# A change to a kernel

A Trainium2 kernel in raw Bass. Each change is traced through the code before it is run; then its result is given, and at the end why.

## The inputs

From the reference program:

~~~python
kernel_name = 'mk_macaron_d4_jaxref_r8_9ecdd6'
~~~

The reference program's inputs, by name, type and shape:

~~~text
L0_attn_x: float32 [4, 512, 128]
L0_attn_wq: float32 [128, 128]
L0_attn_bq: float32 [128]
L0_attn_wu: float32 [128, 128]
L0_attn_bu: float32 [128]
L0_ffn_router_w: float32 [128, 8]
L0_ffn_w0_kernel: float32 [8, 128, 688]
L0_ffn_w1_kernel: float32 [8, 128, 688]
L0_ffn_wo_kernel: float32 [8, 688, 128]
L1_attn_attention_mask: int32 [4, 512]
L1_attn_Wk: float32 [128, 128]
L1_attn_bk: float32 [128]
L1_attn_Wka: float32 [128, 128]
L1_attn_bka: float32 [128]
L1_attn_Wv: float32 [128, 128]
L1_attn_bv: float32 [128]
L1_attn_gamma: float32 [128]
L1_attn_beta: float32 [128]
L1_ffn_w1_w: float32 [512, 128]
L1_ffn_w1_s: float32 [512]
L1_ffn_w2_w: float32 [512, 128]
L1_ffn_w2_s: float32 [512]
L1_ffn_h1_w: float32 [512, 512]
L1_ffn_h1_s: float32 [512]
L1_ffn_h2_w: float32 [512, 512]
L1_ffn_h2_s: float32 [512]
L1_ffn_w3_w: float32 [128, 512]
L1_ffn_w3_s: float32 [128]
L2_attn_Wq: float32 [128, 128]
L2_attn_bq: float32 [128]
L2_attn_Wk: float32 [128, 128]
L2_attn_bk: float32 [128]
L2_attn_Wv: float32 [128, 128]
L2_attn_bv: float32 [128]
L2_attn_Wo: float32 [128, 128]
L2_attn_bo: float32 [128]
L2_ffn_Wr: float32 [128, 8]
L2_ffn_br: float32 [8]
L2_ffn_W_up: float32 [4, 128, 341]
L2_ffn_b_up: float32 [4, 341]
L2_ffn_W_down: float32 [8, 341, 128]
L2_ffn_b_down: float32 [8, 128]
L3_attn_w_q: float32 [128, 128]
L3_attn_w_k: float32 [128, 128]
L3_attn_w_v: float32 [128, 128]
L3_attn_w_o: float32 [128, 128]
L3_ffn_Wr: float32 [128, 8]
L3_ffn_br: float32 [8]
L3_ffn_W1: float32 [8, 128, 512]
L3_ffn_b1: float32 [8, 512]
L3_ffn_W2: float32 [8, 512, 256]
L3_ffn_b2: float32 [8, 256]
L3_ffn_W3: float32 [8, 256, 128]
L3_ffn_b3: float32 [8, 128]
~~~

## The kernel

This version passes the check below. Parts that the changes do not touch are left out, as marked.

~~~python
from contextlib import ExitStack
import numpy as np
import concourse.bass as bass
from concourse import mybir
ALU = mybir.AluOpType
ACT = mybir.ActivationFunctionType
F32 = mybir.dt.float32
BF16 = mybir.dt.bfloat16
F32R = mybir.dt.float32r
I32 = mybir.dt.int32
U32 = mybir.dt.uint32
X = mybir.AxisListType.X
EPS = 1e-5
NT = 16
# ... lines 15 to 22 left out
        self.sem, self.n, self.value, self.counted = sem, 0, {}, False
    def tick(self, *key):
        self.n += 1
        self.value[key] = self.n
        return self.sem, 1
# ... lines 28 to 31 left out
    def at(self, *key):
        return self.sem, self.value[key] if self.counted else 1
    def now(self):
        return self.sem, self.n
# ... lines 36 to 38 left out
    def wait_ge(self, sem, value):
        if value and self.passed.get(sem.name, 0) < value:
            self.passed[sem.name] = value
            self.e.wait_ge(sem, value)
# ... lines 43 to 62 left out
def build(nc, ins, out):
    ctx = ExitStack()
    with ctx:
        signals = []
        def signal(name):
            signals.append(Signal(ctx.enter_context(nc.semaphore(name))))
# ... lines 69 to 71 left out
        bank = [wide[i // 2][:, i % 2 * 512:i % 2 * 512 + 512] for i in range(8)]
# ... lines 73 to 85 left out
        def take(name, n, dt=F32):
            size = -(-n * (2 if dt == BF16 else 4) // 64) * 64
            a = nc.sbuf_base
            for lo, hi in sorted(mem["used"]):
                if a < hi and a + size > lo:
                    a = hi
            assert a + size <= nc.sbuf_top, (name, n, a + size, nc.sbuf_top)
            mem["n"] += 1
            mem["used"].append((a, a + size))
            return nc.alloc_sbuf_tensor_at(f"{name}{mem['n']}", [128, n], dt, offset=a)[:, :]
# ... lines 96 to 103 left out
        def cF(name):
            a, b = CF_AT[name]
            return cf[:, a:b]
# ... lines 107 to 110 left out
        identb, tri, onesb = cB("ident"), cB("tri"), cB("ones")
        te3 = lambda z: z.rearrange("p (t e) -> p t e", e=8)
# ... lines 113 to 118 left out
        step, steppool = signal("dve_step"), signal("pool_step")
# ... lines 120 to 124 left out
        w_hi, w_set, w_lo, x_hi, x_set, x_lo = (signal(n) for n in ("w_hi", "w_set", "w_lo", "x_hi", "x_set", "x_lo"))
        mask_set, rank, slot_set, one_hot, dispatched = (signal(n) for n in ("mask_set", "rank", "slot_set", "one_hot", "dispatched"))
        up_done, gelu_set, down_done, y_done = (signal(n) for n in ("up_done", "gelu_set", "down_done", "y_done"))
        def transpose(e, o, i):
            p = i.shape[0]
            return e.transpose(o, i, ident[0:p, 0:p] if i.dtype == F32 else identb[0:p, 0:p])
# ... lines 131 to 278 left out
        def pre_l0(m):
# ... lines 280 to 283 left out
            hi, lo = XNr[1 - m % 2], XTr[1 - m % 2]
# ... lines 285 to 292 left out
        def l0_ffn(n, pre, prepare):
# ... lines 294 to 304 left out
            ex, tmp, diff, rest, q1, pos = (te3(take(s, 128)) for s in ("ex", "tmp", "diff", "rest", "q1_", "pos"))
            mx, vm = take("mx", 16), take("vm", 16)
            cnt = take("cnt", 64).rearrange("p (g e) -> p g e", e=8)
# ... lines 308 to 524 left out
            def dve(q):
                e = q.e
                t3 = lambda p: p[:, 0:128].rearrange("p (t e) -> p t e", e=8)
                def chain(a):
                    a.then_inc(*step.tick())
                    q.wait_ge(*step.now())
                def first_largest(v, mask, number, *shifted):
                    chain(e.tensor_reduce(mx, v, X, ALU.max))
                    e.tensor_tensor(diff, v, bc8(mx), ALU.subtract).then_inc(*step.tick(*shifted))
# ... lines 534 to 536 left out
                    e.tensor_tensor(mask, tmp, bc8(vm), ALU.is_equal).then_inc(*mask_set.tick(n, number))
# ... lines 538 to 547 left out
                q.wait_ge(*rank.at(n, "count"))
# ... lines 549 to 554 left out
                e.tensor_tensor(pos, q1, tmp, ALU.add).then_inc(*slot_set.tick(n))
                def one(t):
                    q.wait_ge(*slot_set.at(n))
                    q.wait_ge(*x_lo.at(n, 3))
                    e.tensor_tensor(d[t].rearrange("p (e c) -> p e c", e=8), iota[:, 1:65].unsqueeze(1).to_broadcast([128, 8, 64]),
                                    pos[:, t, :].unsqueeze(2).to_broadcast([128, 8, 64]), ALU.is_equal).then_inc(*one_hot.tick(n, t))
# ... lines 561 to 564 left out
                q.wait_ge(*w_lo.at(n, "pad"))
                e.scalar_tensor_tensor(G[:, :, 0:8], ex, 0.5, bc8(mx), ALU.mult, ALU.mult).then_inc(*gates_set.tick(n, "tokens"))
                def product(i, f):
# ... lines 568 to 570 left out
                    e.tensor_tensor(v, v, up_bank(i, f)[1] if f < 5 else up_bank(i, f)[0][64:112, :], ALU.mult).then_inc(*mul_set.tick(n, i, f))
                def low(i, f):
                    fn, r = L0T[f][1], ring(i, f)
                    q.wait_ge(*hid_hi.at(n, i, f))
                    e.tensor_tensor(hid[1][r][0:fn, :], qr[(6 * i + f) % 4][0:fn, :], hid[0][r][0:fn, :].bitcast(F32),
                                    ALU.subtract).then_inc(*hid_set.tick(n, i, f))
# ... lines 577 to 582 left out
                def weigh(k, r, p):
# ... lines 584 to 588 left out
                    e.tensor_tensor(eoq[r].rearrange("p (g n) -> p g n", g=4), p.rearrange("p (g n) -> p g n", g=4),
                                    gs[:, 4 * r:4 * r + 4, k:k + 1].to_broadcast([128, 4, 128]), ALU.mult).then_inc(*gates_set.tick(n, k, r))
                def eo_low(k, r):
                    q.wait_ge(*eo_hi.at(n, k, r))
                    e.tensor_tensor(eo[:, k, 4 * r:4 * r + 4, 1, :], eoq[r].rearrange("p (g n) -> p g n", g=4),
                                    eo[:, k, 4 * r:4 * r + 4, 0, :].bitcast(F32), ALU.subtract).then_inc(*eo_lo.tick(n, k, r))
# ... lines 595 to 630 left out
            def pool(q):
                e = q.e
                def split_in(i, k):
                    w, low = w_in[i % 3][k]
                    q.wait_ge(*w_hi.at(n, i, k))
                    e.tensor_tensor(low, w, wh[i % 2][k].bitcast(F32), ALU.subtract).then_inc(*w_lo.tick(n, i, k))
                def split_out(i):
# ... lines 638 to 640 left out
                    e.tensor_tensor(low[0:48, 640:], w[0:48, 640:], woh[i % 2][0:48, 640:].bitcast(F32),
                                    ALU.subtract).then_inc(*w_lo.tick(n, i, "out"))
# ... lines 643 to 649 left out
                e.memset(G[:, :, 8:32], 0.0).then_inc(*w_lo.tick(n, "pad"))
# ... lines 651 to 705 left out
        def pre_l1(m):
# ... lines 707 to 709 left out
            raw = {s: both[s][0] for s in size}
            W = {s: (take(s + "h", size[s], F32R), both[s][1]) for s in size}
            v4 = lambda z: z.rearrange("p (k n) -> p k n", k=4)
            def sp(q):
                e = q.e
                for s in ("w1", "w2"):
                    e.dma_start(raw[s], ins[s + "T"]).then_inc(*pre_in[m % 2].land(m))
                for s in ("h1", "h2"):
                    e.dma_start(v4(raw[s]), ins[s + "T"].rearrange("(k p) n -> p k n", p=128)).then_inc(*pre_in[m % 2].land(m))
# ... lines 719 to 722 left out
            def act(q):
                q.wait_ge(*pre_in[m % 2].at(m))
                for s in raw:
                    q.e.copy(W[s][0], raw[s]).then_inc(*w_hi.tick(m, s))
            def dve(q):
                q.wait_ge(*pre_in[m % 2].at(m))
                for s in raw:
                    q.wait_ge(*w_hi.at(m, s))
                    q.e.tensor_tensor(W[s][1], raw[s], W[s][0].bitcast(F32), ALU.subtract).then_inc(*w_set.tick(m, s))
            return Pre(sp, (v4(w3), sc, s3, W), act=act, dve=dve)
        def l1_ffn(n, pre, prepare):
# ... lines 734 to 740 left out
            tmp = take("tmp", 512)
# ... lines 742 to 794 left out
            def act(q):
                e = q.e
                def halve_x(c):
                    if c >= 2:
                        q.wait_ge(*l1_b.at(n, c - 2, 3))
                    e.copy(xx[c % 2][0], xT[:, c * 512:(c + 1) * 512]).then_inc(*x_hi.tick(n, c))
# ... lines 801 to 810 left out
                def up(c):
                    for f in range(4):
# ... lines 813 to 817 left out
                        e.copy(h[:, f * 512:(f + 1) * 512], t).then_inc(*l1_h_hi.tick(n, c, f))
                    if c + 1 < CHUNKS:
                        halve_x(c + 1)
                def h1(c):
                    for f in range(4):
# ... lines 823 to 827 left out
                        e.copy(g[:, f * 512:(f + 1) * 512], t).then_inc(*l1_g_hi.tick(n, c, f))
# ... lines 829 to 845 left out
            def dve(q):
                e = q.e
                def halve_x(c):
                    q.wait_ge(*x_hi.at(n, c))
                    e.tensor_tensor(xx[c % 2][1], xT[:, c * 512:(c + 1) * 512], xx[c % 2][0].bitcast(F32), ALU.subtract).then_inc(*x_set.tick(n, c))
                def lower(i, f, t, done):
                    s = slice(f * 512, (f + 1) * 512)
                    e.tensor_tensor(hr[i][1][:, s], t, hr[i][0][:, s].bitcast(F32), ALU.subtract).then_inc(*done)
                def up(c):
                    for f in range(4):
# ... lines 856 to 858 left out
                        e.scalar_tensor_tensor(t, bank[place["b", c, f]], sc[:, 1, f:f + 1], t, ALU.mult, ALU.mult).then_inc(*l1_q.tick(n, "b", c, f))
# ... lines 860 to 868 left out
                def down(c):
                    for j in range(4):
# ... lines 871 to 873 left out
                        e.scalar_tensor_tensor(y, bank[place["down", c, j]][:, 0:128], 0.5, s3, ALU.mult, ALU.mult).then_inc(*step.tick(n, "down", c, j))
# ... lines 875 to 905 left out
        def pre_l1_attn(m):
# ... lines 907 to 933 left out
            def turn_dve(q, c):
                q.wait_ge(*w4_turn.at(c))
                q.e.tensor_scalar(xT[:, c * 512:(c + 1) * 512], bank[place["x", c]], cols[:, 0:1], cols[:, 1:2], ALU.mult,
                                  ALU.add).then_inc(*w4_xt.tick("x", c))
            def project_pe(q, c):
                s = slice(c * 512, (c + 1) * 512)
# ... lines 940 to 948 left out
            def project_act(q, c):
                s = slice(c * 512, (c + 1) * 512)
# ... lines 951 to 960 left out
            def project_pool(q, c):
                s = slice(c * 512, (c + 1) * 512)
                q.wait_ge(*key_set.at("w", c))
                q.e.tensor_tensor(kk[:, s], kw[:, s], keys[c % 2], ALU.mult).then_inc(*kk_set.tick(c))
# ... lines 965 to 970 left out
            def dve(q):
                q.wait_ge(*pre_in[m % 2].at(m))
                q.e.tensor_scalar(cols[:, 3:4], cols[:, 3:4], 128 ** -0.5, None, ALU.mult).then_inc(*step.tick("bias"))
# ... lines 974 to 978 left out
        def l1_attn(n, pre, prepare):
# ... lines 980 to 984 left out
            ones = cF("onesrow")
# ... lines 986 to 1007 left out
            def dve(q):
                e = q.e
                def pool_keys(c):
                    s = slice(c * 512, (c + 1) * 512)
                    q.wait_ge(*key_set.at("w", c))
                    e.tensor_tensor_scan(cum[:, s], ones, kw[:, s], 0.0, ALU.mult, ALU.add).then_inc(*step.tick())
# ... lines 1014 to 1017 left out
                    e.tensor_tensor(kk[:, s], kk[:, s], cum[:, s], ALU.mult).then_inc(*step.tick())
                    q.wait_ge(*step.now())
                    e.tensor_tensor_scan(cum[:, s], ones, kk[:, s], 0.0, ALU.mult, ALU.add).then_inc(*step.tick())
                    q.wait_ge(*step.now())
                    e.tensor_tensor(pr[:, s], cum[:, s], vals[:, s], ALU.mult).then_inc(*pool_set.tick(c))
# ... lines 1023 to 1053 left out
        l2_m_hi, l2_m_lo, l2_y = (signal(n) for n in ("l2_m_hi", "l2_m_lo", "l2_y"))
        found, counted, gate_set = (signal(n) for n in ("found", "counted", "gate_set"))
        l2_add = signal("l2_add")
        def pre_l2(m):
# ... lines 1058 to 1063 left out
            hi, lo = XNr[1 - m % 2], XTr[1 - m % 2]
# ... lines 1065 to 1075 left out
            def early(q, k):
                e = q.e
                q.wait_ge(*pre_in[m % 2].at(m))
                if k == 0:
                    e.tensor_copy(wuh, wu).then_inc(*w_lo.tick(m, "up high"))
                    q.wait_ge(*w_lo.now())
                    e.tensor_tensor(wul, wu, wuh.bitcast(F32), ALU.subtract).then_inc(*w_lo.tick(m, "up"))
                else:
                    r, o = slice(0, 128 if k < 3 else 86), slice((k - 1) * 1024, k * 1024)
                    e.tensor_copy(wdh[r, o], wd[r, o]).then_inc(*w_lo.tick(m, "down high", k))
                    q.wait_ge(*w_lo.now())
                    e.tensor_tensor(wdl[r, o], wd[r, o], wdh[r, o].bitcast(F32), ALU.subtract).then_inc(*w_lo.tick(m, "down", k))
            def halve_act(q, c):
                q.wait_ge(*xt_set.at(m, c))
                q.e.copy(cut(hi, c), cut(XT[m % 2], c)).then_inc(*x_hi.tick(m, c))
            def halve_pool(q, c):
                q.wait_ge(*x_hi.at(m, c))
                q.e.tensor_tensor(cut(lo, c), cut(XT[m % 2], c), cut(hi, c).bitcast(F32), ALU.subtract).then_inc(*x_lo.tick(m, c))
            return Pre(sp, (wrb, bu, (wuh, wul), (wdh, wdl), (hi, lo)), route=wr, early=early, halve_act=halve_act, halve_pool=halve_pool)
        def l2_ffn(n, pre, prepare):
            m = n + 1
# ... lines 1097 to 1137 stand in the diff
                    o, fn = g * FM + L2T[f][0], rows(f)
                    cut = slice(i // 4 * 512, i // 4 * 512 + 512)
                    q.wait_ge(*x_lo.at(n, i // 4))
                    q.wait_ge(*w_lo.at(n, "up"))
                    if k >= 3:
                        q.wait_ge(*gelu_set.at(n, *ups[k - 3]))
                    mm3(e, bank[k % 3][0:fn, :], part(whu, slice(None), slice(o, o + fn)),
                        part(xs, slice(None), cut)).then_inc(*up_done.tick(n, i, f))
                def down(i, j):
                    p = y_bank(i, j // 2)[:, j % 2 * 256:j % 2 * 256 + 256]
                    if j % 2 == 0 and i >= 2:
                        q.wait_ge(*(l2_y.at(n, i - 2, j // 2) if i - 2 < SAVED else l2_add.at(n, i - 2, 1, j + 1)))
                    for f in range(3):
                        fn = rows(f) + (f == 2)
                        o, w = f * 512 + j * 128, f * 1024 + i % 4 * 256
                        q.wait_ge(*l2_m_lo.at(n, i, f))
                        q.wait_ge(*w_lo.at(n, "down", f + 1))
                        a = mm3(e, p, part(hl[i % 3], slice(0, fn), slice(o, o + 128)), part(whd, slice(0, fn), slice(w, w + 256)),
                                start=(f == 0), stop=(f == 2))
                    a.then_inc(*down_done.tick(n, i, j))
# ... lines 1158 to 1163 stand in the diff
                        down(i, k)
                    elif i == 13:
                        for c in range(3):
                            finish_pe(q, m, c, stage, nxt)
                finish_pe(q, m, 3, stage, nxt)
# ... lines 1169 to 1176 stand in the diff
                    if i >= 2:
                        q.wait_ge(*l2_m_lo.at(n, i - 2, f))
                    q.wait_ge(*up_done.at(n, i, f))
# ... lines 1180 to 1186 stand in the diff
                    q.wait_ge(*down_done.at(n, i, 2 * p + 1))
                    e.copy(ysb[i][:, p * 512:(p + 1) * 512], y_bank(i, p)).then_inc(*l2_y.tick(n, i, p))
                for s, i, k in order:
                    if s == "up":
                        up(i, k)
                    elif s == "down" and k % 2 == 1 and i < SAVED:
                        save(i, k // 2)
                    elif s == "end" and i == 13:
                        for c in range(3):
                            finish_act(q, m, c, stage, nxt)
                finish_act(q, m, 3, stage, nxt)
            def dve(q):
                e = q.e
                def chain(a):
                    a.then_inc(*step.tick())
                    q.wait_ge(*step.now())
                q.wait_ge(*logits.at(n))
                q.wait_ge(*pre_in[n % 2].at(n))
# ... lines 1205 to 1240 stand in the diff
                        for j in range(4):
                            t = 4 * c + j
                            y = ysb[i][:, j * 256:(j + 1) * 256] if i < SAVED else y_bank(i, j // 2)[:, j % 2 * 256:j % 2 * 256 + 256]
                            if h == 0:
                                q.wait_ge(*(l2_y.at(n, i, j // 2) if i < SAVED else down_done.at(n, i, j | 1)))
                            if h == 1 or g > 0:
                                q.wait_ge(*l2_add.at(n, i - 1 + h, 1 - h, j))
                            e.scalar_tensor_tensor(x[:, t, :], y[:, h * 128:h * 128 + 128], gate[:, t, 2 * g + h:2 * g + h + 1], x[:, t, :],
                                                   ALU.mult, ALU.add).then_inc(*l2_add.tick(n, i, h, j))
                    if g == 3:
# ... lines 1251 to 1261 stand in the diff
                    q.wait_ge(*l2_m_hi.at(n, i, f))
                    e.tensor_tensor(l[0:fn, o], mid[i % 2][0:fn, o], h[0:fn, o].bitcast(F32), ALU.subtract).then_inc(*l2_m_lo.tick(n, i, f))
                for s, i, k in order:
                    if s == "up":
                        low(i, k)
                    elif s == "end" and i in (9, 11, 13):
                        finish_pool(q, m, (i - 9) // 2, nxt)
                finish_pool(q, m, 3, nxt)
            def sp(q):
                q.wait_ge(*found.at(n, 0))
                nxt.sp(q)
# ... lines 1273 to 1282 left out
        pr_mm, pr_q, pr_k, pr_v, pr_eq, pr_ek, pr_bias = (signal("lin_" + n) for n in ("mm", "q", "k", "v", "eq", "ek", "bias"))
# ... lines 1284 to 1297 left out
        def l2_attn(n, pre, prepare):
# ... lines 1299 to 1301 left out
            q_, tq, o, k_, tk, v = (take(s, 2048) for s in ("lq", "tq", "lo", "lk", "tk", "lv"))
            kv = take("kv", 512)
            nxt = prepare(m)
            bc4 = lambda z: z.unsqueeze(1).to_broadcast([128, 4, 128])
            r4 = lambda z: z.rearrange("p (t n) -> p t n", t=4)
            sl = lambda c: slice(c * 512, (c + 1) * 512)
            tl = lambda c, j: slice(c * 512 + j * 128, c * 512 + (j + 1) * 128)
# ... lines 1309 to 1360 left out
            def act(q):
# ... lines 1362 to 1368 left out
                for c in range(CHUNKS):
# ... lines 1370 to 1372 left out
                    e.copy(o[:, sl(c)], bank[place["read", c]]).then_inc(*lin_o.tick(c))
# ... lines 1374 to 1376 left out
            def dve(q):
                e = q.e
                def project(c):
# ... lines 1380 to 1387 left out
                    e.tensor_tensor(r4(k_[:, s]), r4(p), bc4(bkb), ALU.add).then_inc(*pr_k.tick(c))
# ... lines 1389 to 1392 left out
                    e.tensor_tensor(r4(v[:, s]), r4(p), bc4(bvb), ALU.add).then_inc(*pr_v.tick(c))
# ... lines 1394 to 1396 left out
                def outer(c):
                    q.wait_ge(*lin_outer.at(c))
                    e.tensor_tensor(kv[:, c * 128:(c + 1) * 128], bank[place["outer", c]][:, 0:128], cF("blockdiag"), ALU.mult).then_inc(*lin_kv.tick(c))
                def add(c):
# ... lines 1401 to 1403 left out
                    e.tensor_tensor(xc, xc, r4(bank[place["out", c]]), ALU.add).then_inc(*xsum.tick(m, c))
# ... lines 1405 to 1459 left out
        def l3_ffn(n, pre, prepare):
# ... lines 1461 to 1467 left out
            tmp, mask, mh, wi, cmp8 = (te3(take(s, 128)) for s in ("tmp", "mask", "mh", "wi", "cmp"))
            mx, vm, te, slf, here = (take(s, 16) for s in ("mx", "vm", "te", "slf", "here"))
            mb = take("mb", 128, BF16)
            tot, ahead = take("tot", 128), take("ahead", 128)
# ... lines 1472 to 1482 left out
            et = lambda z: z.rearrange("p (e t) -> p e t", e=8)
# ... lines 1484 to 1499 left out
            def pe(q):
# ... lines 1501 to 1503 left out
                e.matmul(bank[2][:, 0:128], onesb, mb, start=True, stop=True).then_inc(*rank.tick(n))
# ... lines 1505 to 1554 left out
            def act(q):
# ... lines 1556 to 1558 left out
                e.copy(xh[0], xn[:, :, :].rearrange("p t n -> p (t n)")).then_inc(*x_hi.tick(n))
                def fetch(i):
# ... lines 1561 to 1563 left out
                    e.copy(xr[i % 2][0], place["fetch", i, 0][:, 0:256]).then_inc(*x_hi.tick(n, i))
                    q.wait_ge(*ex_load[i % 4].at(n, i))
                    e.copy(wh[i % 2][0][0], wb[i % 4][0]).then_inc(*w_hi.tick(n, i, 1))
                    if i >= 2:
                        q.wait_ge(*down_done.at(n, i - 2, 1))
                    e.copy(wh[i % 2][1][0], wb[i % 4][1].rearrange("p k n -> p (k n)")).then_inc(*w_hi.tick(n, i, 2))
# ... lines 1570 to 1592 left out
            def dve(q):
                e = q.e
                def chain(a):
                    a.then_inc(*step.tick())
                    q.wait_ge(*step.now())
# ... lines 1598 to 1604 left out
                chain(e.tensor_tensor_scan(ahead, cF("scanreset"), tot, 0.0, ALU.mult, ALU.add))
# ... lines 1606 to 1608 left out
                chain(e.tensor_tensor_scan(cum, cF("onesrow")[:, 0:8], n8, 0.0, ALU.mult, ALU.add))
                chain(e.tensor_tensor(cmp8, cum.unsqueeze(1).to_broadcast([128, NT, 8]), te3(cF("i16")), ALU.is_le))
                chain(e.tensor_reduce(te, cmp8, X, ALU.add))
                e.tensor_scalar(te.bitcast(I32), te, 7.0, None, ALU.min).then_inc(*l3_te.tick(n))
# ... lines 1613 to 1620 left out
                def fetch(i):
                    if i < EARLY:
# ... lines 1623 to 1626 left out
                        for t in range(NT):
                            e.tensor_scalar(hot[i][:, t * 256:(t + 1) * 256], iota[:, 0:256], here[:, t:t + 1], None,
                                            ALU.is_equal).then_inc(*one_hot.tick(n, i, t))
                    q.wait_ge(*x_hi.at(n, i))
                    e.tensor_tensor(xr[i % 2][1], place["fetch", i, 0][:, 0:256], xr[i % 2][0].bitcast(F32),
                                    ALU.subtract).then_inc(*x_set.tick(n, i, 0))
                    q.wait_ge(*w_hi.at(n, i, 1))
                    e.tensor_tensor(wh[i % 2][0][1], wb[i % 4][0], wh[i % 2][0][0].bitcast(F32), ALU.subtract).then_inc(*w_set.tick(n, i, 1))
                    q.wait_ge(*w_hi.at(n, i, 2))
                    e.tensor_tensor(wh[i % 2][1][1], wb[i % 4][1].rearrange("p k n -> p (k n)"), wh[i % 2][1][0].bitcast(F32),
                                    ALU.subtract).then_inc(*w_set.tick(n, i, 2))
                def up(i):
                    for f in range(4):
# ... lines 1640 to 1645 left out
                        e.tensor_tensor(hr[i % 2][1][:, s], v, hr[i % 2][0][:, s].bitcast(F32), ALU.subtract).then_inc(*l3_h.tick(n, i, f))
                def last(i):
# ... lines 1648 to 1651 left out
                    e.tensor_tensor(yr[i % 2], place["last", i, 0][:, 0:256].rearrange("p (h n) -> p h n", h=2),
                                    wb[i % 4][4].unsqueeze(1).to_broadcast([128, 2, 128]), ALU.add).then_inc(*l3_y.tick(n, i, 0))
# ... lines 1654 to 1666 left out
            def pool(q):
                e = q.e
                q.wait_ge(*x_hi.at(n))
                e.tensor_tensor(xh[1], xn[:, :, :].rearrange("p t n -> p (t n)"), xh[0].bitcast(F32), ALU.subtract).then_inc(*x_lo.tick(n))
# ... lines 1671 to 1686 left out
            def sp(q):
                e = q.e
                def load_w(i):
# ... lines 1690 to 1695 left out
                    one = lambda name: ins[name][ex]
                    done = ex_load[i % 4]
                    e.dma_start(u, one("L3_ffn_W1").rearrange("a p n -> (a p) n")).then_inc(*done.land(n, i))
                    e.dma_start(v, one("L3_ffn_W2").rearrange("a (k p) n -> (a p) k n", p=128)).then_inc(*done.land(n, i))
                    e.dma_start(w, one("L3_ffn_W3").rearrange("a (k p) n -> (a p) k n", p=128)).then_inc(*done.land(n, i))
                    e.dma_start(bc, one("b12c").rearrange("a p n -> (a p) n")).then_inc(*done.land(n, i))
                    e.dma_start(b3, one("L3_ffn_b3").to_broadcast([128, 128])).then_inc(*done.land(n, i))
# ... lines 1703 to 1741 left out
        def pre_attention(kind, m):
# ... lines 1743 to 1761 left out
            def act(q):
# ... lines 1763 to 1765 left out
                q.e.copy(parts[1], rem).then_inc(*qk_second.tick(m, 0))
                q.wait_ge(*qk_rest.at(m, 0))
                q.e.copy(parts[2], rem).then_inc(*qk_third.tick(m, 0))
            def dve(q):
# ... lines 1770 to 1773 left out
                e.tensor_tensor(rem, full, parts[0], ALU.subtract).then_inc(*qk_rem.tick(m, 0))
                q.wait_ge(*qk_second.at(m, 0))
                e.tensor_tensor(rem, rem, parts[1], ALU.subtract).then_inc(*qk_rest.tick(m, 0))
# ... lines 1777 to 1781 left out
        def attention(kind, n, pre, prepare):
# ... lines 1783 to 1814 left out
            order = []
            def ahead(i):
# ... lines 1817 to 1889 left out
            def pe(q):
# ... lines 1891 to 1943 left out
                def stage_o(t, k):
# ... lines 1945 to 1947 left out
                    for b in range(4):
# ... lines 1949 to 1952 left out
                        else:
                            q.wait_ge(*ve_set.at(n, NT - 1))
# ... lines 1955 to 1959 left out
                def turn(c, p):
# ... lines 1961 to 1972 left out
                if kind == 3:
                    for t in range(NT):
                        project_v(t)
                    q.wait_ge(*ve_set.at(n, NT - 1))
# ... lines 1977 to 2010 left out
            def act(q):
                e = q.e
                def project(i, k):
                    rem, parts, full = sbuf[i % n_buf]
                    if k == 0:
# ... lines 2016 to 2019 left out
                        else:
                            if i >= n_buf:
                                q.wait_ge(*scr_in[i - n_buf].at(n))
                            e.copy(parts[0], bank[place_p["proj", i]]).then_inc(*qk_high.tick(n, i))
                    elif k == 2:
                        q.wait_ge(*qk_rem.at(n, i))
                        e.copy(parts[1], rem).then_inc(*qk_second.tick(n, i))
                    elif k == 4:
                        q.wait_ge(*qk_rest.at(n, i))
                        e.copy(parts[2], rem).then_inc(*qk_third.tick(n, i))
                def put(t, b):
# ... lines 2031 to 2034 left out
                    e.copy(queries(pieces[(t // 4) % 2][0][96:K], t, b), i_).then_inc(*at_mrow.tick(n, t, b))
                def values(t):
# ... lines 2037 to 2039 left out
                    e.copy(vq[t % 2], bank[7]).then_inc(*at_v.tick(n, t))
# ... lines 2041 to 2050 left out
                def turn(c, p):
# ... lines 2052 to 2054 left out
                    e.copy(otr[c % 2], p).then_inc(*at_oT.tick(n, c))
                for i, k in proj:
                    project(i, k)
                if kind == 3:
                    q.wait_ge(*ve_one.at(n))
                    for t in range(NT):
                        q.wait_ge(*ve_mm.at(n, t))
                        e.copy(ve[:, t, :, 0:8], bank[place_p["v", t]][:, 0:128].rearrange("p (h d) -> p h d", h=16)).then_inc(*ve_set.tick(n, t))
# ... lines 2063 to 2083 left out
            def dve(q):
                e = q.e
                def project(i, k):
# ... lines 2087 to 2090 left out
                    elif k == 1:
                        q.wait_ge(*(qk_first if kind == 0 else qk_high).at(n, i))
                        e.tensor_tensor(rem, full if kind == 0 else bank[place_p["proj", i]], parts[0], ALU.subtract).then_inc(*qk_rem.tick(n, i))
                    elif k == 3:
                        q.wait_ge(*qk_second.at(n, i))
                        e.tensor_tensor(rem, rem, parts[1], ALU.subtract).then_inc(*qk_rest.tick(n, i))
                def order_keys(i, lo, hi, key):
                    q.wait_ge(*rows_in.at(n))
                    q.wait_ge(*(k_first.at(n) if (i, lo) == (0, 0) else k_src.at(n, i)))
                    if i >= 2:
                        q.wait_ge(*at_b.at(n, 4 * i - 5, 7, 1))
                    e.tensor_copy(pieces[i % 2][1][0:96, :].rearrange("p (g c t) -> p g c t", g=16, c=16)[:, 4 * lo:4 * hi, :, :],
                                  src[0:96, :].rearrange("p (c g t) -> p g c t", g=16, c=16)[:, 4 * lo:4 * hi, :, :]).then_inc(*k_set.tick(n, i, key))
# ... lines 2104 to 2112 left out
                def split(t):
# ... lines 2114 to 2119 left out
                    e.tensor_scalar(p0, v(mxa[t % 3]), -1.0, None, ALU.mult).then_inc(*step.tick())
                    q.wait_ge(*step.now())
                    e.scalar_tensor_tensor(v(mneg), v(mxa[t % 3]), -1.0, p0, ALU.mult, ALU.subtract).then_inc(*step.tick())
# ... lines 2123 to 2125 left out
                    e.tensor_tensor(p2, v(mneg), p1, ALU.subtract).then_inc(*at_split.tick(n, t))
# ... lines 2127 to 2165 left out
            def pool(q):
                e = q.e
                def close(t):
                    dst = osb[:, t, :].rearrange("p (c d) -> p c d", d=8) if kind == 0 else osb[:, :, t * 8:t * 8 + 8]
                    q.wait_ge(*at_rc.at(n, t))
                    e.tensor_tensor(dst, ot[t % 2].rearrange("p (c m) -> p c m", m=32)[:, :, 0:8],
                                    rcs[t % 2].unsqueeze(2).to_broadcast([128, 16, 8]), ALU.mult).then_inc(*at_norm.tick(n, t))
                def add_bias(c):
                    xc = x[:, 4 * c:4 * c + 4, :]
                    q.wait_ge(*pre_in[n % 2].at(n))
                    e.tensor_tensor(xc, xc, bub.unsqueeze(1).to_broadcast([128, 4, 128]), ALU.add).then_inc(*at_bias.tick(n, c))
# ... lines 2177 to 2193 left out
            def sp(q):
                e = q.e
                def load_run(i, o, side, p0, p1, lo, hi, done, key):
# ... lines 2197 to 2201 left out
                    else:
                        o, v = o[:, lo:hi, :], v[:, 4 * i + lo:4 * i + hi, :]
# ... lines 2204 to 2206 left out
                def load_queries(i, lo, hi):
                    if i >= 2:
                        q.wait_ge(*at_b.at(n, 4 * i - 5, 7, 1))
                    done = q_first if (i, lo) == (0, 0) else q_load[i % 2]
                    for r in (0, 24, 48):
                        load_run(i, pieces[i % 2][0][r:r + 24, :], 0, 0, 3, lo, hi, done, () if done is q_first else (i,))
                def load_keys(i, lo, hi):
                    if kind == 0:
                        if i >= 1:
                            q.wait_ge(*k_set.at(n, i - 1, 1 if i == 1 else 3))
                        dst, done = src, k_first if (i, lo) == (0, 0) else k_src
                    else:
                        if i >= 2:
                            q.wait_ge(*at_b.at(n, 4 * i - 5, 7, 1))
                        dst, done = pieces[i % 2][1], k_first if (i, lo) == (0, 0) else k_load[i % 2]
                    for j, p0, p1 in ((0, 0, 3), (1, 1, 3), (1, 0, 1), (2, 2, 3), (2, 0, 2)):
                        r = 24 * j + 8 * ((p0 - j) % 3)
                        load_run(i, dst[r:r + 8 * (p1 - p0), :], len(ws) - 1, p0, p1, lo, hi, done, () if done is k_first else (i,))
# ... lines 2225 to 2232 left out
                if kind == 0:
                    e.dma_start(src[72:96, :].bitcast(F32), rows[0:24]).then_inc(*rows_in.land(n))
                    for lo, hi in parts0:
                        load_keys(0, lo, hi)
                        load_queries(0, lo, hi)
# ... lines 2238 to 2243 left out
                else:
                    for lo, hi in parts0:
                        load_queries(0, lo, hi)
                        load_keys(0, lo, hi)
# ... lines 2248 to 2250 left out
                for s, i, u in order:
# ... lines 2252 to 2286 left out
        for n in range(LAST):
            mem["used"] = list(held[n])
            s, nxt = made[n][1](n, nxt, prepare)
            stages.append((s, nxt))
# ... lines 2291 to 2353 left out
        for s in signals:
            s.n, s.counted = 0, True
        block = ctx.enter_context(nc.Block())
        @block.sync
        def _(e):
            sp_program(Queue(e))
        @block.gpsimd
        def _(e):
            pool_program(Queue(e))
        @block.scalar
        def _(e):
            act_program(Queue(e))
        @block.vector
        def _(e):
            dve_program(Queue(e))
        @block.tensor
        def _(e):
            pe_program(Queue(e))
def constants():
    f, b = {}, {}
    r = np.arange(128)
    f["ident"] = np.eye(128)
# ... lines 2376 to 2383 stand in the diff
    f["i16"] = np.tile(np.repeat(np.arange(16), 8), (128, 1))
    f["blockdiag"] = (r[:, None] // 8 == r[None, :] // 8)
    b["ident"] = np.eye(128)
    b["tri"] = r[:, None] < r[None, :]
    b["ones"] = np.ones((128, 128))
    s = np.zeros((128, 32))
    for part in range(3):
        for d in range(8):
            s[part * 8 + d, d] = 1
    s[96, 8] = 1
    b["sel"] = s
    def pack(d):
        at, o = {}, 0
# ... lines 2397 to 2399 left out
        return np.concatenate([np.asarray(v, np.float32) for v in d.values()], 1).astype(np.float32), at
    return pack(f), pack(b)
def key_rows(blocks):
    z = np.zeros((24 + 3 * blocks, 8192), np.uint16)
    for part in range(3):
        for kb in range(blocks):
            z[24 + part * blocks + kb, (np.arange(8192) % 512) // (512 // blocks) == kb] = 0x3F80
    return z.view(np.float32)
# ... lines 2408 to 2419 left out
def kernel(**inputs):
# ... lines 2421 to 2423 left out
    arrays = {n: np.ascontiguousarray(inputs[n]) for n in _INS}
    for n, src in _TRANSPOSED.items():
        arrays[n] = np.ascontiguousarray(np.transpose(inputs[src]))
    for n in ("w1_s", "w2_s", "h1_s", "h2_s"):
        arrays[n] = np.ascontiguousarray(np.reshape(inputs["L1_ffn_" + n], (4, 128)).T)
    bup = np.zeros((128, 4, 3), np.float32)
    for f, (f0, fn) in enumerate(L2T):
        bup[0:fn, :, f] = np.transpose(inputs["L2_ffn_b_up"][:, f0:f0 + fn])
    arrays["bup"] = bup
    arrays["b12c"] = np.ascontiguousarray(np.concatenate(
        [np.transpose(np.reshape(inputs["L3_ffn_" + n], (8, -1, 128)), (0, 2, 1)) for n in ("b1", "b2")], 2))
    arrays["key_rows0"], arrays["key_rows3"] = key_rows(1), key_rows(4)
    arrays["const_f"], arrays["const_b"] = CONST_F, CONST_B
    ins = {n: nc.dram_tensor(f"in_{n}", a.shape, mybir.dt.from_np(a.dtype), kind="ExternalInput").ap()
           for n, a in arrays.items()}
    ins["scratch"] = nc.dram_tensor("scratch", (2, 16, 24, 2048), BF16, kind="Internal").ap()
    ins["sorted_x"] = nc.dram_tensor("sorted_x", (3840, 128), F32, kind="Internal").ap()
    ins["sorted_y"] = nc.dram_tensor("sorted_y", (3840, 128), F32, kind="Internal").ap()
# ... lines 2442 to 2445 left out
~~~

## The check

Each version is built for the chip and then run in the instruction-level simulator with its race detector on. The run must end, and the outputs must be finite and agree with the reference within bounds. A version can fail by a data race, a semaphore race, a deadlock, NaN or inf, wrong values, a read of memory that it has not written, or a refusal by the build. The simulator fills memory that was never written with NaN and refuses most reads of bytes that still belong to an earlier tile. The race detector takes semaphore waits and drains, with what follows from them, as order. Queue order serves between TensorE's matmuls and transposes, except in the row-tile case below; on another engine it does not order a compute instruction's write after an earlier compute instruction's read, whatever the distance. It also counts as data races, when nothing orders them, two engines on one PSUM bank and 32-partition quadrant, reads included; two matmuls from different row tiles of one tiling mode into one bank and quadrant; and two Pool instructions in which different Q7 cores both read or both write the same 16 partitions, the cores being counted from each operand's start partition. A wait on an engine's compute instruction covers its earlier compute instructions. Most reads of SBUF or PSUM bytes last written under another tensor's name are refused, padding included.

## Change 1, to the kernel above

~~~diff
--- before.py
+++ after.py
@@ -1097,41 +1097,46 @@
             SAVED = 11
             wrb, bu, whu, whd, xs = pre.buf
             raw, tmp, gate = (te3(take(s, 128)) for s in ("raw", "tmp", "gate"))
-            mx, cnt, need = take("mx", 16), take("cnt", 24), take("need", 8)
-            cmpb = take("cmp", 384, BF16)
+            mx, cnt, need = take("mx", 16), take("cnt", 4), take("need", 1)
+            rawT, gtT, eqT, pref = (take(s, 128) for s in ("rawT", "gtT", "eqT", "pref"))
+            junk = take("junk", 128, BF16)
             mid = [take("mid", 3 * 512) for _ in range(2)]
             hl = [fine("mid", 3 * 512) for _ in range(3)]
             ysb = [take("ysb", 1024) for _ in range(SAVED)]
-            sel = [take("sel", 32).rearrange("p (j e) -> p j e", e=8) for _ in range(2)]
-            cand = take("cand", 24).rearrange("p (j e) -> p j e", e=8)
-            tot, ahead = take("tot", 128), take("ahead", 128)
+            sel, cand = [take("sel", 4) for _ in range(2)], take("cand", 3)
             nxt = prepare(m)
-            cmp_t = lambda o: cmpb[:, o:o + 128].rearrange("p (t e) -> p t e", e=8)
-            b8 = lambda z: z.unsqueeze(1).to_broadcast([128, NT, 8])
             bits = list(range(28, -1, -2))
             rows = lambda f: 128 if f < 2 else 85
             ups = [(i, f) for i in range(16) for f in range(3)]
             up_at = {u: k for k, u in enumerate(ups)}
-            order, counts, since = [("up", *u) for u in ups[0:6]], 0, 9.0
+            order = [("up", 0, 0), ("turn", 0, 0), ("up", 0, 1), ("up", 0, 2), ("count", 0, 0), ("up", 1, 0), ("up", 1, 1), ("up", 1, 2)]
+            asked = [("count", s, 0) for s in range(1, 16)] + [("back", 0, 0)]
+            since = 9.0
             for i in range(16):
                 for j in range(4):
                     for item, size in [(("down", i, j), 1.25)] + ([(("up", i + 2, j), 0.7)] if i + 2 < 16 and j < 3 else []):
-                        if since > 2.6 and counts < 16:
-                            order.append(("count", counts, 0))
-                            counts, since = counts + 1, 0.0
+                        if since > 2.2 and asked:
+                            order.append(asked.pop(0))
+                            since = 0.0
                         order.append(item)
                         since += size
                 order.append(("end", i, 0))
             y_bank = lambda i, p: bank[4 + (2 * i + p) % 4]
             def pe(q):
                 e = q.e
+                def turn_probabilities():
+                    q.wait_ge(*found.at(n, "raw"))
+                    transpose(e, bank[3][:, 0:128], raw.rearrange("p t e -> p (t e)")).then_inc(*counted.tick(n, "raw"))
+                def turn_gates():
+                    q.wait_ge(*gate_set.at(n))
+                    transpose(e, bank[3][:, 0:128], pref).then_inc(*counted.tick(n, "gates"))
                 def count(s):
                     q.wait_ge(*found.at(n, s))
                     if s < 15:
-                        a = e.matmul(bank[3][:, 0:384], onesb, cmpb[:, 0:384], start=True, stop=True)
+                        a = e.matmul(bank[3][:, 0:3], cF("same"), cnt[:, 0:3], start=True, stop=True)
                     else:
-                        e.matmul(bank[3][:, 0:256], onesb, cmpb[:, 0:256], start=True, stop=True)
-                        a = e.matmul(bank[3][:, 256:384], tri, cmpb[:, 128:256], start=True, stop=True)
+                        e.matmul(bank[3][:, 0:1], cF("same"), cnt[:, 0:1], start=True, stop=False)
+                        a = e.matmul(bank[3][:, 0:1], cF("earlier"), cnt[:, 1:2], start=False, stop=True)
                     a.then_inc(*counted.tick(n, s))
                 def up(i, f):
                     g, k = i % 4, up_at[i, f]
@@ -1158,6 +1163,10 @@
                 for s, i, k in order:
                     if s == "count":
                         count(i)
+                    elif s == "turn":
+                        turn_probabilities()
+                    elif s == "back":
+                        turn_gates()
                     elif s == "up":
                         up(i, k)
                     elif s == "down":
@@ -1169,8 +1178,6 @@
             def act(q):
                 e = q.e
                 router_act(q, n, tmp)
-                for h, l in hl:
-                    e.copy(h[64:128, 1024:1536], cF("onesrow")[64:128, :]).then_inc(*l2_m_hi.tick(n, "ones"))
                 def up(i, f):
                     fn, o = rows(f), slice(f * 512, (f + 1) * 512)
                     z = mid[i % 2][0:fn, o]
@@ -1180,7 +1187,7 @@
                     e.activation(z, bank[up_at[i, f] % 3][0:fn, :], ACT.Silu, bias=bu[0:fn, i % 4, f:f + 1]).then_inc(*gelu_set.tick(n, i, f))
                     if i >= 3:
                         q.wait_ge(*down_done.at(n, i - 3, 3))
-                    q.wait_ge(*l2_m_hi.at(n, "ones"))
+                    q.wait_ge(*w_lo.at(n, "ones"))
                     q.wait_ge(*gelu_set.now())
                     e.copy(hl[i % 3][0][0:fn, o], z).then_inc(*l2_m_hi.tick(n, i, f))
                 def save(i, p):
@@ -1205,36 +1212,32 @@
                 lg = te3(lg_sb[:, :])
                 chain(e.tensor_tensor(tmp, lg, wrb.unsqueeze(1).to_broadcast([128, NT, 8]), ALU.add))
                 router_dve(q, n, tmp, raw, tmp, mx)
-                chain(e.memset(sel[0][:, 3, :], 0.0))
-                r4 = raw.unsqueeze(1).to_broadcast([128, 3, NT, 8])
+                e.memset(sel[0][:, 3:4], 0.0).then_inc(*found.tick(n, "raw"))
+                q.wait_ge(*counted.at(n, "raw"))
+                chain(e.tensor_copy(rawT, bank[3][:, 0:128]))
                 for s, bit in enumerate(bits):
-                    now, lo = sel[s % 2], sel[s % 2][:, 3, :]
+                    now, lo = sel[s % 2], sel[s % 2][:, 3:4]
                     for j in range(3):
-                        a = e.tensor_scalar(cand[:, j, :].bitcast(I32), lo.bitcast(I32), (j + 1) << bit, None, ALU.bitwise_or)
+                        a = e.tensor_scalar(cand[:, j:j + 1].bitcast(I32), lo.bitcast(I32), (j + 1) << bit, None, ALU.bitwise_or)
                     chain(a)
-                    e.tensor_tensor(cmpb.rearrange("p (j t e) -> p j t e", j=3, e=8), r4, cand.unsqueeze(2).to_broadcast([128, 3, NT, 8]),
-                                    ALU.is_ge).then_inc(*found.tick(n, s))
+                    for j in range(3):
+                        a = e.tensor_scalar(junk, rawT, cand[:, j:j + 1], 0.0, ALU.is_ge, ALU.add, accum_out=cnt[:, j:j + 1])
+                    a.then_inc(*found.tick(n, s))
                     q.wait_ge(*counted.at(n, s))
-                    chain(e.tensor_reduce(cnt.rearrange("p (j e) -> p j e", e=8),
-                                          bank[3][:, 0:384].rearrange("p (j t e) -> p j e t", j=3, e=8), X, ALU.add))
-                    chain(e.scalar_tensor_tensor(now[:, 0:3, :], cnt.rearrange("p (j e) -> p j e", e=8), 256.0, cand, ALU.is_ge, ALU.mult))
-                    chain(e.tensor_reduce(sel[1 - s % 2][:, 3, :], now.rearrange("p j e -> p e j"), X, ALU.max))
-                lo = sel[1][:, 3, :]
-                gt, eq = cmp_t(0), cmp_t(128)
-                e.tensor_tensor(gt, raw, b8(lo), ALU.is_gt)
-                e.tensor_tensor(eq, raw, b8(lo), ALU.is_equal).then_inc(*found.tick(n, 15))
+                    chain(e.scalar_tensor_tensor(now[:, 0:3], bank[3][:, 0:3], 256.0, cand, ALU.is_ge, ALU.mult))
+                    chain(e.tensor_reduce(sel[1 - s % 2][:, 3:4], now, X, ALU.max))
+                lo = sel[1][:, 3:4]
+                e.tensor_scalar(gtT, rawT, lo, 0.0, ALU.is_gt, ALU.add, accum_out=cnt[:, 0:1])
+                e.tensor_scalar(eqT, rawT, lo, 0.0, ALU.is_equal, ALU.add, accum_out=cnt[:, 1:2]).then_inc(*found.tick(n, 15))
+                q.wait_ge(*found.now())
+                e.tensor_tensor_scan(pref, cF("onesrow")[:, 0:128], eqT, 0.0, ALU.mult, ALU.add)
                 q.wait_ge(*counted.at(n, 15))
-                et = lambda z: z.rearrange("p (e t) -> p e t", e=8)
-                chain(e.tensor_copy(et(tot), bank[3][:, 128:256].rearrange("p (t e) -> p e t", e=8)))
-                chain(e.tensor_reduce(cnt[:, 0:8], bank[3][:, 0:128].rearrange("p (t e) -> p e t", e=8), X, ALU.add))
-                e.tensor_scalar(need, cnt[:, 0:8], -1.0, 256.0, ALU.mult, ALU.add)
-                chain(e.tensor_tensor_scan(ahead, cF("scanreset"), tot, 0.0, ALU.mult, ALU.add))
-                chain(e.tensor_tensor(ahead, ahead, tot, ALU.subtract))
-                chain(e.tensor_tensor(tmp, te3(bank[3][:, 256:384]), ahead.rearrange("p (e t) -> p t e", e=8), ALU.add))
-                chain(e.tensor_tensor(tmp, tmp, b8(need), ALU.is_lt))
-                chain(e.tensor_tensor(tmp, tmp, eq, ALU.mult))
-                chain(e.tensor_tensor(tmp, gt, tmp, ALU.add))
-                chain(e.scalar_tensor_tensor(gate, tmp, 0.5, raw, ALU.mult, ALU.mult))
+                chain(e.tensor_scalar(need, bank[3][:, 0:1], -1.0, 256.0, ALU.mult, ALU.add))
+                chain(e.scalar_tensor_tensor(eqT, pref, need, eqT, ALU.is_le, ALU.mult))
+                chain(e.tensor_tensor(gtT, gtT, eqT, ALU.add))
+                e.scalar_tensor_tensor(pref, gtT, 0.5, rawT, ALU.mult, ALU.mult).then_inc(*gate_set.tick(n))
+                q.wait_ge(*counted.at(n, "gates"))
+                chain(e.tensor_copy(gate, te3(bank[3][:, 0:128])))
                 for i in range(16):
                     c, g = i // 4, i % 4
                     for h in range(2):
@@ -1251,11 +1254,10 @@
                         finish_dve(q, m, c, nxt, ready=l2_add.at(n, i, 1, 3))
             def pool(q):
                 e = q.e
-                for k in range(3):
-                    q.wait_ge(*l2_m_hi.at(n, "ones"))
-                    o = slice(1024, 1536)
-                    e.tensor_tensor(hl[k][1][64:128, o], cF("onesrow")[64:128, :], cF("onesrow")[64:128, :], ALU.subtract).then_inc(*steppool.tick())
-                q.wait_ge(*steppool.now())
+                for h, l in hl:
+                    one = cF("onesrow")[64:128, :]
+                    e.tensor_tensor(l[64:128, 1024:1536], one, one, ALU.subtract)
+                    e.tensor_copy(h[64:128, 1024:1536], one).then_inc(*w_lo.tick(n, "ones"))
                 def low(i, f):
                     fn, o = rows(f), slice(f * 512, (f + 1) * 512)
                     h, l = hl[i % 3]
@@ -2376,8 +2378,8 @@
     f["iota"] = np.tile(np.arange(512), (128, 1))
     f["mhalf"] = np.full((128, 16), -0.5)
     f["ridx"] = np.tile(8 - np.arange(8), (128, 16))
-    g, e = np.arange(16)[:, None] // 2, np.arange(8)[None, :]
-    f["coff"] = np.tile(((e // 2) * 128 + ((e % 2) ^ (g % 2)) * 64 + 1).reshape(1, 128), (128, 1))
+    f["same"] = (r[:, None] % 8 == r[None, :] % 8)
+    f["earlier"] = f["same"] & (r[:, None] < r[None, :])
     f["onesrow"] = np.ones((128, 512))
     f["scanreset"] = np.tile((np.arange(128) % 16 != 0), (128, 1))
     f["k256"] = np.tile(256 * np.arange(8), (128, 8))
~~~

### Trace

1. Hunks in order.
 - Allocations: `cnt` 24→4 columns, `need` 8→1, `sel` 32→4, `cand` 24→3; `cmpb`, `tot`, `ahead` go; `rawT`, `gtT`, `eqT`, `pref` (128 fp32) and `junk` (128 bf16) come.
 - `order` gains "turn" and "back" and a 2.2 threshold.
 - PE: two transposes and smaller matmuls, all in `bank[3]`.
 - ACT: the ones copies go, and the wait moves to `w_lo.at(n, "ones")`.
 - DVE: the search runs on transposed data with `accum_out`; signals `found`, `counted`, `gate_set`.
 - Pool: writes rows 64:128 of `h` and `l`, three `w_lo` ticks.
 - Constants: `coff` out, `same` and `earlier` in.

2. Space. Out: `cmpb` 768, `tot` and `ahead` 1024, `cnt` 128→64, `sel` 256→128, `cand` 128→64. In: four times 512, plus 256. The net is +256 bytes, and the constants add 512 bytes per partition. The stage total cannot be formed from the printed lines. Growth is small, so an overflow is unlikely.

3. Does the layout hold? `transpose(e, bank[3][:, 0:128], raw...)` puts column t*8+e on partition t*8+e, with token p along the free dimension. `same` is r%8 == c%8, so `same.T @ cnt` gives every partition the total of its expert over 16 tiles. That equals the old sum over p and t. All operands are fp32, the values are at most 2048, and 3 columns fit a bank.

4. Search, first trip. `memset(sel[0][:, 3:4])` ticks found "raw". A wait on it covers the earlier `raw` writes, so PE's transpose is ordered. DVE waits counted "raw", then chains the copy to `rawT`. That wait also puts the memset before the read of `lo`, through PE. `cand` is written in three columns and `chain(a)` covers all three. The counts use `cand` as a pointer scalar, `found` 0 ticks on the third, and PE multiplies. `scalar_tensor_tensor(now[:, 0:3], bank[3][:, 0:3], 256.0, cand, ...)` has one PSUM input, which the Trainium skill's PSUM page allows VectorE. A chained max follows into `sel[1][:, 3:4]`.

5. Trip s=7 uses now=`sel[1]` and writes `sel[0][:, 3:4]`. `cnt` is rewritten only after `counted` 6, hence after PE read it. `cand` was last read in the chained select. Last trip s=14: bit 0, now=`sel[0]`, result in `sel[1]`, and the next line takes `lo = sel[1][:, 3:4]`. The slots agree.

6. `junk` is written three times running on DVE with no wait between. Is that a hazard? Nothing ever reads it, so no read precedes a write; only write after write on one queue remains. The check names write after read as unordered by queue and does not name this case. The next trip's writes follow chains. This stays a small doubt. Its bf16 output is not the accumulator; `accum_out` is fp32 `cnt`, so low-precision accumulation has no clear hold.

7. Final selection. The two matmuls at s=15 share column 0: start on `same`×gt, then add `earlier`×eq. The result is the greater count plus equals in earlier tiles, so `need` = 256 − that. `pref` is the inclusive scan of `eqT`; `pref <= need` matches the old exclusive-count `< need`. Order: the scan follows `q.wait_ge(*found.now())`; `need` is chained and covers the scan; `eqT` in place is chained; `gtT` is chained; `pref` is overwritten only after its reader is chained. Values and order agree.

8. `bank[3]`. PE writes for count s after `found` s, which follows DVE's chained read of trip s−1. `turn_gates` waits `gate_set`, which follows the chained read of column 0. DVE's copy into `gate` waits counted "gates". ACT and the `up` and `down` matmuls use banks 0 to 2 and 4 to 7. The first transpose waits on a DVE tick behind `logits`, as the first count did, with no foreign wait dropped between. The finishing stage's banks are left out. DVE's last read of bank 3 precedes every `l2_add`.

9. Deadlock? Before the loop PE issues up(0,0), turn, up(0,1), up(0,2), count 0 and up(1,*). From PE, DVE needs only the turn and count 0 there. `asked` has 16 items; by hand at i=0: one before down(0,0), one after 3.2, one after 2.65; so about 2.7 of weight each against 7.1 per i. They run out near i=6. The first PE wait on DVE's additions is `l2_add.at(n, 11, ...)` in down(13,0), far later. ACT and Pool ignore "turn" and "back". No cycle.

10. Pool at stage start. The old wait on ACT's ones is gone, so do `h` and `l` writes land on bytes the previous stage still reads? `mem["used"] = list(held[n])` reuses scratch. Pool's last chunk there is `halve_pool`, with `q.wait_ge(*x_hi.at(m, c))` for c=3. The ACT copy behind it waits `xt_set` for chunk 3, after the previous stage's last sum and its matmuls. The callers are left out, but `x_lo.at(n, 3)` requires that call, and any earlier read hangs before it. The same wait puts the constants' load in the past.

11. Pool cores. The new operands all start at partition 64, so both instructions of a trip use the same cores. The next Pool work starts at partition 0 and writes `l` rows 64:85 in `low(i, 2)`. It waits `l2_m_hi`, and ACT's copy had waited `w_lo` "ones", so it is ordered. Against the earlier `halve_pool`, starting at partition 0, the bytes differ (`hi`, `lo`, `XT` against `onesrow`, `hl`) though the partitions match. No printed wait separates them. If the detector ignores addresses, this is a race; the old wait on ACT did not visibly depend on that Pool instruction either.

12. `w_lo` must have one owner. Printed Pool code ticks it in `split_in`, `split_out` and "pad"; DVE lows tick `w_set`. `early` ticks it too, on a queue whose caller is left out, and it precedes this stage. The key "ones" ticked three times keeps the last value, so ACT waits for all three.

13. Constants. `same` and `earlier` are boolean [128,128], packed to fp32. `coff` has no printed user. `scanreset` stays for the l3 scan. The local `g, e` have no printed later use.

14. Weighing. Arithmetic, slots and bank order agree. The riskiest access is Pool's unguarded write of `h` and `l` rows, closed by `q.wait_ge(*x_hi.at(m, c))` for chunk 3. Remaining doubts are the Pool core pairing and the repeated `junk` writes. A pass is forecast, with a data race the likeliest alternative.

Verdict before the run: it passes the check (chance of passing: 71 in 100).

### Result

The version failed with a data race.

~~~text
RaceCondition: Single-core race (core 0)
WRITE(junk253_305) without proper synchronization with prior op WRITE(junk253_305) which is DVE instruction #1302, but this WRITE is only synchronized with DVE instructions through #1301.
Prior Instruction I-9580 : DVE TensorScalarPtr wait:S[dve_step]>=180 out=[dt.bfloat16@junk253_305_set:[[128, 128], [1, 128]], dt.float32@cnt247_299_set:[[4, 128], [1, 1]]] in=[dt.float32@rawT249_301_set:[[128, 128], [1, 128]], dt.float32@cand275_327_set:[[3, 128], [1, 1]], 0] op0=AluOpType.is_ge reverse0=False op1=AluOpType.add reverse1=False apply_transpose=False is_tensor_scalar_addr=False is_scalar_tensor_tensor=False is_tensor_tensor_scan=False negate_second_output=False 
Current Instruction I-9581 : DVE TensorScalarPtr out=[dt.bfloat16@junk253_305_set:[[128, 128], [1, 128]], dt.float32@cnt247_299_set+1:[[4, 128], [1, 1]]] in=[dt.float32@rawT249_301_set:[[128, 128], [1, 128]], dt.float32@cand275_327_set+1:[[3, 128], [1, 1]], 0] op0=AluOpType.is_ge reverse0=False op1=AluOpType.add reverse1=False apply_transpose=False is_tensor_scalar_addr=False is_scalar_tensor_tensor=False is_tensor_tensor_scan=False negate_second_output=False 
~~~

## Trying a fix

Step 6 raised this as a small doubt: in trip 0, I-9581 (`cnt` column 1) rewrites all of `junk253_305` after I-9580 (#1302), but is synchronized only through #1301. Each trip needs three distinct discard tiles. `gtT`, `eqT` and `pref` are idle then, so neither space nor waits are added.

~~~diff
--- before.py
+++ after.py
@@ -1100,5 +1100,4 @@
             mx, cnt, need = take("mx", 16), take("cnt", 4), take("need", 1)
             rawT, gtT, eqT, pref = (take(s, 128) for s in ("rawT", "gtT", "eqT", "pref"))
-            junk = take("junk", 128, BF16)
             mid = [take("mid", 3 * 512) for _ in range(2)]
             hl = [fine("mid", 3 * 512) for _ in range(3)]
@@ -1222,5 +1221,5 @@
                     chain(a)
                     for j in range(3):
-                        a = e.tensor_scalar(junk, rawT, cand[:, j:j + 1], 0.0, ALU.is_ge, ALU.add, accum_out=cnt[:, j:j + 1])
+                        a = e.tensor_scalar((gtT, eqT, pref)[j], rawT, cand[:, j:j + 1], 0.0, ALU.is_ge, ALU.add, accum_out=cnt[:, j:j + 1])
                     a.then_inc(*found.tick(n, s))
                     q.wait_ge(*counted.at(n, s))
~~~

The three writes of a trip now go to separate tiles. Reuse in the next trip follows `counted` s, which follows `found` s on the third write and so covers all three; the final `gtT`, `eqT` and scan writes follow `counted` 14. Space falls by 256 bytes. Discarded values become fp32, while `cnt` is unchanged. The remaining risk is a fault hidden behind this one, in the final selection or the Pool core pairing of step 11. Chance of passing: 83 in 100.

The patched version passed the check.

The run confirms that the message's race is gone and that no second one lay behind it; the patched version was not run on a chip. The patch cures the fault, adds no wait and keeps the change, giving up only the bf16 scratch tile. "Each trip needs three distinct discard tiles" is too strong: a wait between the writes would also order them. No other printed place repeats the slip.

## Why change 1 failed

The rule that decides the case comes from the message: on DVE, queue order does not order a write after an earlier write of the same bytes. Before the change, one `tensor_tensor` per trip wrote all of `cmpb`, and the wait on `counted` stood before the next trip's write.

On a chip the overlap would be harmless here (not run); the counts go to separate `cnt` columns.

The trace in hindsight. Step 6 went wrong. It saw the three writes of `junk` with no wait between, then kept them as "a small doubt" because "Nothing ever reads it" and because the check's text did not name write after write on one queue. That took the absence of a rule for permission. The check accepts semaphore waits and drains as order and, among compute instructions, gives queue order only to TensorE's matmuls and transposes, except in the row-tile case. The printed code follows that: `chain(a)` comes after three writes to separate columns, `cand[:, j:j + 1]`, whereas all three counts name the whole of `junk`.

Step 14 then forecast a pass and ranked the doubt beside the Pool pairing of step 11, which the patched version leaves unchanged, so that pairing was not a fault for the check. Step 9's "about 2.7 of weight each" is loose: the printed sizes give gaps from 2.5 to 3.2, which does not alter its conclusion.

To carry over. When a DVE instruction is kept only for its `accum_out`, check its discarded main output too: consecutive instructions that write the same bytes of one scratch tile with no wait or drain between are a write-after-write race for this checker, even if nothing reads the tile.
